# A change to a kernel

A Trainium2 kernel in Tile for eight cores. Each change is traced through the code before it is run; then its result is given, and at the end why.

## The inputs

The reference program's inputs, by name, type and shape, before any split over the cores:

~~~text
x: bfloat16 [2708, 512]
adj: bfloat16 [2708, 2708]
L0_gnn_W: bfloat16 [512, 512]
L0_gnn_b: bfloat16 [512]
L2_gnn_W_sa: bfloat16 [512, 512]
L2_gnn_a_sa: bfloat16 [1, 1024]
L2_gnn_W_gcnb: bfloat16 [512, 512]
L2_gnn_b_gcnb: bfloat16 [512]
L2_gnn_Wa: bfloat16 [1, 1024]
L2_gnn_ba: bfloat16 [1]
L2_gnn_Wb: bfloat16 [1, 1024]
L2_gnn_bb: bfloat16 [1]
L3_gnn_weight: bfloat16 [512, 512]
~~~

## The kernel

This version passes the check below.

~~~python
import math
from concourse import bass, mybir
BF = mybir.dt.bfloat16
F16 = mybir.dt.float16
F32 = mybir.dt.float32
A = mybir.AluOpType
AF = mybir.ActivationFunctionType
N = 2708
D = 512
NT = 22
OWN = 339
ROWS = [(0, 128), (128, 128), (256, 83)]
PIECES = [(0, 8), (8, 16), (16, 22)]
E_SHIFT = 64.0
def kt(t):
    return 128 if t < NT - 1 else N - 128 * (NT - 1)
def input_shard_spec():
    return {}
def kernel(tc, ins, outs):
    nc = tc.nc
    x, adj, out = ins["x"], ins["adj"], outs[0]
    groups = [list(range(8))]
    from contextlib import ExitStack
    with ExitStack() as es:
        cpool = es.enter_context(tc.sbuf_pool(name="const", bufs=1))
        wk = es.enter_context(tc.sbuf_pool(name="work", bufs=2))
        pp = es.enter_context(tc.psum_pool(name="ps", bufs=8))
        def const(shape, dt, name):
            return cpool.tile(shape, dt, name=name)
        def bank(dt=F32):
            return pp.tile([128, 512 if dt == F32 else 1024], dt, name="bank", tag="bank")
        yg = cpool.tile([128, NT, D], F16, name="yg", tag="yg")
        x1g = const([128, NT, D], F16, "x1g")
        x2g = const([128, NT, D], F16, "x2g")
        bag = const([128, NT, D], BF, "bag")
        srg = const([128, NT], F32, "srg")
        ces = ExitStack()
        cc = ces.enter_context(
            tc.collective(
                replica_groups=groups,
                shared_outs=[yg[:], x1g[:], x2g[:], bag[:], srg[:]],
                sems=15,
            )
        )
        sem_i = [0]
        E = mybir.EngineType
        es.enter_context(tc.manual_schedule(engines={E.PE, E.DVE, E.Activation, E.Pool, E.SP}))
        def gather(dst, src, p, width):
            nonlocal cc
            sem = cc.sems[sem_i[0]]
            sem_i[0] += 1
            t0, t1 = PIECES[p]
            def v(ap3):
                return ap3
            if p < 2:
                d = dst[:, t0:t1, :] if width > 1 else dst[:, t0:t1]
                pat = "R (c q) f -> S (q R) c f" if width > 1 else "R (c q) f -> S (q R) (c f)"
                inc = cc.remote_dma_broadcast_einops(d, src[:], remote_sem=sem, repeat=pat, sizes={"q": 16})
                cc.wait_inc(sem, inc, acquire=[d])
            else:
                d1 = dst[:, t0 : t1 - 1, :] if width > 1 else dst[:, t0 : t1 - 1]
                d2 = dst[0:24, t1 - 1, :] if width > 1 else dst[0:24, t1 - 1 : t1]
                pat = "R (c q) f -> S (q R) c f" if width > 1 else "R (c q) f -> S (q R) (c f)"
                inc = cc.remote_dma_broadcast_einops(d1, src[0:80], remote_sem=sem, repeat=pat, sizes={"q": 16})
                inc += cc.remote_dma_broadcast_einops(
                    d2, src[80:83], remote_sem=sem, repeat="R q f -> S (q R) f"
                )
                cc.wait_inc(sem, inc, acquire=[d1, d2])
        warm = const([128, 1], F32, "warm")
        w0n = cpool.tile([128, 4, D], BF, name="w0n", tag="wn")
        nc.scalar.dma_start(out=w0n[:], in_=ins["L0_gnn_W"][:].rearrange("(t p) f -> p t f", p=128))
        pid = nc.sync.partition_id()
        pid = nc.s_assert_within(nc.sync.snap(pid), 0, 7)
        lrow = nc.s_assert_within(nc.sync.snap(pid - (pid // 4) * 4 + 2704), 2704, 2707)
        av = adj[0:2704, :].rearrange("(m r) f -> r m f", r=8)
        xv = x[0:2704, :].rearrange("(m r) f -> r m f", r=8)
        natall = cpool.tile([128, 3, N], BF, name="natall", tag="nat")
        nat = [natall[:, i, :] for i in range(3)]
        xo = [cpool.tile([128, D], BF, name=f"xo{i}", tag=f"xo{i}") for i in range(3)]
        for i, (o, n) in enumerate(ROWS):
            m = min(n, 338 - o)
            if i < 2:
                nc.sync.dma_start(out=xo[i][:m], in_=xv[bass.ds(pid, 1), o : o + m, :])
            if i == 1:
                nc.sync.dma_start(out=xo[2][:82], in_=xv[bass.ds(pid, 1), 256:338, :])
                nc.sync.dma_start(out=xo[2][82:83], in_=x[bass.ds(lrow, 1), :])
            nc.sync.dma_start(out=nat[i][:m], in_=av[bass.ds(pid, 1), o : o + m, :])
            if m < n:
                nc.sync.dma_start(out=nat[i][m:n], in_=adj[bass.ds(lrow, 1), :])
        b0b = const([128, D], BF, "b0b")
        nc.sync.dma_start(out=b0b[:], in_=ins["L0_gnn_b"][:].unsqueeze(0).broadcast_to([128, D]))
        nc.vector.memset(warm[:], 0.0)
        nc.scalar.activation(warm[:], warm[:], AF.Exp)
        identb = const([128, 128], BF, "identb")
        nc.gpsimd.memset(identb[:], 0.0)
        nc.gpsimd.affine_select(
            out=identb[:], in_=identb[:], pattern=[[-1, 128]], compare_op=A.not_equal, fill=1.0, base=0,
            channel_multiplier=1,
        )
        onesh = const([128, 128], F16, "onesh")
        nc.vector.memset(onesh[:], 1.0)
        ones16 = const([128, 1], F16, "ones16")
        nc.vector.memset(ones16[:], 16.0)
        nhalf = const([128, 1], F32, "nhalf")
        nc.gpsimd.memset(nhalf[:], -0.5)
        nc.vector.memset(srg[:], 0.0)
        adjT = const([128, NT, OWN], BF, "adjT")
        nc.vector.memset(adjT[:, NT - 1, :], 0.0)
        def zt():
            return wk.tile([128, D], F32, name="z", tag="z", bufs=4)
        def small(name, w=1):
            return wk.tile([128, w], F32, name=name, tag=name, bufs=4)
        def rpow(dst, src):
            nc.gpsimd.tensor_tensor(dst, src, nhalf[: src.shape[0]], A.pow)
        def w_transposes(wn, wt, func):
            for h in range(2):
                pb = bank(BF)
                for k in range(2):
                    f = 2 * h + k
                    for o in range(4):
                        c = k * 512 + o * 128
                        nc.tensor.transpose(pb[:, c : c + 128], wn[:, o, f * 128 : f * 128 + 128], identb[:])
                nc.scalar.activation(wt[:, 2 * h : 2 * h + 2, :], pb[:].rearrange("p (a b) -> p a b", a=2), func)
        pbw = bank()
        for _ in range(7):
            nc.tensor.matmul(
                pbw[:], onesh[:], onesh[:].unsqueeze(1).broadcast_to([128, 4, 128]), start=True, stop=True
            )
        w0t = cpool.tile([128, 4, D], BF, name="w0t", tag="wt")
        incT = const([128, NT, OWN], F16, "incT")
        scr = incT[:, 0:8, :].rearrange("p a b -> p (a b)")[:, 0:N]
        rs3 = const([128, 3], F32, "rs3")
        d3 = const([128, 3], F32, "d3")
        c3 = const([128, 3], F32, "c3")
        nc.vector.memset(c3[:], 1.0)
        nc.vector.memset(rs3[:], 1.0)
        dd = [d3[:, i : i + 1] for i in range(3)]
        ys = [cpool.tile([128, D], F16, name=f"ys{i}", tag=f"ys{i}") for i in range(3)]
        xT = cpool.tile([128, 4, OWN], BF, name="xT", tag="xT")
        act_copy, dve_copy = nc.scalar.copy, nc.vector.tensor_copy
        def nat_transposes(i, a, b, eng):
            o, n = ROWS[i]
            pb = bank(BF)
            for t in range(a, b):
                k = kt(t)
                c = (t - a) * 128
                nc.tensor.transpose(pb[:k, c : c + n], nat[i][:n, 128 * t : 128 * t + k], identb[:n, :n])
            pv = pb[:].rearrange("p (a b) -> p a b", a=8)
            full = min(b, NT - 1)
            eng(adjT[:, a:full, o : o + n], pv[:, : full - a, :n])
            if b == NT:
                eng(adjT[: kt(b - 1), b - 1, o : o + n], pv[: kt(b - 1), b - 1 - a, :n])
        def count(i):
            n = ROWS[i][1]
            nc.vector.tensor_scalar(scr[:n], nat[i][:n], 0.0, 0.0, A.is_gt, A.add, accum_out=c3[:n, i : i + 1])
        def row_sum(i):
            n = ROWS[i][1]
            nc.vector.tensor_scalar(scr[:n], nat[i][:n], 1.0, 1.0, A.mult, A.add, accum_out=rs3[:n, i : i + 1])
            rpow(dd[i][:n], rs3[:n, i : i + 1])
        def x_transposes(i, eng):
            o, n = ROWS[i]
            pb = bank(BF)
            for f in range(4):
                nc.tensor.transpose(pb[:, f * 128 : f * 128 + n], xo[i][:n, f * 128 : f * 128 + 128], identb[:n, :n])
            eng(xT[:, :, o : o + n], pb[:, 0:512].rearrange("p (a b) -> p a b", a=4)[:, :, 0:n])
        yacc = [None] * 3
        def y_matmul(i):
            o, n = ROWS[i]
            yacc[i] = bank()
            for f in range(4):
                nc.tensor.matmul(yacc[i][:n], xT[:, f, o : o + n], w0t[:, f, :], start=f == 0, stop=f == 3)
        def y_out(i):
            n = ROWS[i][1]
            nc.scalar.activation(ys[i][:n], yacc[i][:n], AF.Identity, scale=dd[i][:n])
            gather(yg, ys[i], i, D)
        for h, eng in ((0, act_copy), (1, dve_copy)):
            pb = bank(BF)
            for k in range(2):
                f = 2 * h + k
                for o in range(4):
                    c = k * 512 + o * 128
                    nc.tensor.transpose(pb[:, c : c + 128], w0n[:, o, f * 128 : f * 128 + 128], identb[:])
            eng(w0t[:, 2 * h : 2 * h + 2, :], pb[:].rearrange("p (a b) -> p a b", a=2))
        x_transposes(0, act_copy)
        y_matmul(0)
        row_sum(0)
        x_transposes(1, act_copy)
        x_transposes(2, act_copy)
        y_out(0)
        nat_transposes(0, 0, 8, act_copy)
        row_sum(1)
        nat_transposes(0, 8, 16, dve_copy)
        y_matmul(1)
        nat_transposes(0, 16, 22, act_copy)
        y_out(1)
        nat_transposes(1, 0, 8, dve_copy)
        y_matmul(2)
        row_sum(2)
        nat_transposes(1, 8, 16, act_copy)
        nat_transposes(1, 16, 22, dve_copy)
        y_out(2)
        acc0 = [bank() for _ in range(3)]
        def part_rows(acc, w, rhs, i, p):
            o, n = ROWS[i]
            for t in range(*PIECES[p]):
                k = kt(t)
                nc.tensor.matmul(acc[:n], w[:k, t, o : o + n], rhs[:k, t, :], start=t == 0, stop=t == NT - 1)
        part_rows(acc0[0], adjT, yg, 0, 0)
        nat_transposes(2, 0, 8, act_copy)
        count(0)
        count(1)
        nat_transposes(2, 8, 16, dve_copy)
        nat_transposes(2, 16, 22, act_copy)
        part_rows(acc0[1], adjT, yg, 1, 0)
        junk = const([1, 8], F16, "junk")
        nc.sync.dma_start(out=junk[:], in_=ys[2][0:1, 0:8])
        alb = const([128, 2, D], BF, "alb")
        nc.sync.dma_start(
            out=alb[:],
            in_=ins["L2_gnn_a_sa"][:].rearrange("a (k f) -> a k f", k=2).broadcast_to([128, 2, D]),
        )
        wsa = const([128, 4, D], BF, "wsa")
        nc.sync.dma_start(out=wsa[:], in_=ins["L2_gnn_W_sa"][:].rearrange("(t p) f -> p t f", p=128))
        wg = const([128, 4, D], BF, "wg")
        nc.sync.dma_start(out=wg[:], in_=ins["L2_gnn_W_gcnb"][:].rearrange("(t p) f -> p t f", p=128))
        w3n = cpool.tile([128, 4, D], BF, name="w3n", tag="wn")
        nc.sync.dma_start(out=w3n[:], in_=ins["L3_gnn_weight"][:].rearrange("(t p) f -> p t f", p=128))
        wab1 = const([128, 4, 2], BF, "wab1")
        wab2 = const([128, 2, D], BF, "wab2")
        bab = const([128, 2], BF, "bab")
        bgb = const([128, D], BF, "bgb")
        nc.sync.dma_start(out=bgb[:], in_=ins["L2_gnn_b_gcnb"][:].unsqueeze(0).broadcast_to([128, D]))
        for k, (w, b) in enumerate([("L2_gnn_Wa", "L2_gnn_ba"), ("L2_gnn_Wb", "L2_gnn_bb")]):
            with nc.allow_non_contiguous_dma(reason="small weight column"):
                nc.sync.dma_start(
                    out=wab1[:, :, k], in_=ins[w][0, 0:D].rearrange("(t p) -> p t", p=128)
                )
            nc.sync.dma_start(out=wab2[:, k, :], in_=ins[w][:, D : 2 * D].broadcast_to([128, D]))
            nc.sync.dma_start(out=bab[:, k : k + 1], in_=ins[b][:].unsqueeze(0).broadcast_to([128, 1]))
        def stats(z, n):
            st = small("st", 6)
            mv = small("mv", 2)
            nc.vector.bn_stats(st[:n], z[:n])
            nc.vector.bn_aggr(mv[:n], st[:n])
            return mv
        def rstd_of(mv, n):
            ve = small("ve")
            rs = small("rs")
            nc.vector.tensor_scalar(ve[:n], mv[:n, 1:2], 1e-5, None, A.add)
            rpow(rs[:n], ve[:n])
            return rs
        part_rows(acc0[0], adjT, yg, 0, 1)
        part_rows(acc0[0], adjT, yg, 0, 2)
        h3 = const([128, 3], F32, "h3")
        id3 = const([128, 3], F32, "id3")
        ideg = [id3[:, i : i + 1] for i in range(3)]
        hb = const([128, OWN], F16, "hb")
        pre = [cpool.tile([128, D], F32, name=f"pre{i}", tag=f"pre{i}") for i in range(3)]
        def pre_row(i):
            n = ROWS[i][1]
            nc.gpsimd.tensor_tensor(pre[i][:n], xo[i][:n], b0b[:n], A.add)
        def pre_row2(i):
            n = ROWS[i][1]
            dy = zt()
            nc.scalar.activation(dy[:n], ys[i][:n], AF.Identity, scale=dd[i][:n])
            nc.gpsimd.tensor_tensor(pre[i][:n], pre[i][:n], dy[:n], A.add)
        def inc_mask(a, b):
            s = (slice(None), slice(a, b), slice(None))
            nc.vector.tensor_scalar(incT[s], adjT[s], 0.0, None, A.is_gt)
        def inc_mul(a, b):
            s = (slice(None), slice(a, b), slice(None))
            nc.vector.tensor_tensor(
                incT[s], incT[s], hb[:].unsqueeze(1).broadcast_to([128, b - a, OWN]), A.mult
            )
        def inc_add(a, b):
            s = (slice(None), slice(a, b), slice(None))
            nc.vector.tensor_tensor(incT[s], incT[s], adjT[s], A.add)
        count(2)
        for i in range(3):
            pre_row(i)
        pre_row2(0)
        cm = const([128, 3], F32, "cm")
        nc.vector.tensor_scalar(cm[:], c3[:], 1e-24, None, A.max)
        nc.gpsimd.tensor_tensor(h3[:], cm[:], nhalf[:].broadcast_to([128, 3]), A.pow)
        inc_mask(0, 8)
        hc = const([128, 3], F32, "hc")
        nc.vector.tensor_scalar(hc[:], h3[:], 60000.0, None, A.min)
        pbh = bank()
        for i, (o, n) in enumerate(ROWS):
            dg = wk.tile([128, 128], F16, name="dgh", tag="dgh", bufs=8)
            nc.vector.tensor_scalar(dg[:n, :n], identb[:n, :n], hc[:n, i : i + 1], None, A.mult)
            nc.tensor.matmul(pbh[:, o : o + n], onesh[:n, :], dg[:n, :n], start=True, stop=True)
        nc.scalar.copy(hb[:], pbh[:, :OWN])
        inc_mask(8, 22)
        pre_row2(1)
        pre_row2(2)
        x1 = [cpool.tile([128, D], F16, name=f"x1_{i}", tag=f"x1_{i}") for i in range(3)]
        vcol = const([128, 4, 2], F32, "vcol")
        vb = const([128, 2, D], F16, "vb")
        def v_product(f, k):
            pr = wk.tile([128, D], F32, name="vprod", tag="vprod", bufs=2)
            nc.gpsimd.tensor_tensor(pr[:], wsa[:, f, :], alb[:, k, :], A.mult)
            nc.scalar.activation(pr[:], pr[:], AF.Copy, accum_out=vcol[:, f, k : k + 1])
        def l0_end(i, fill):
            n = ROWS[i][1]
            z = zt()
            nc.vector.scalar_tensor_tensor(z[:n], acc0[i][:n], dd[i][:n], pre[i][:n], A.mult, A.add)
            mv = stats(z, n)
            rs = rstd_of(mv, n)
            fill()
            nc.vector.tensor_scalar(x1[i][:n], z[:n], mv[:n, 0:1], rs[:n], A.subtract, A.mult)
            gather(x1g, x1[i], i, D)
        inc_mul(0, 4)
        l0_end(0, lambda: inc_mul(4, 7))
        inc_mul(7, 8)
        inc_add(0, 4)
        part_rows(acc0[1], adjT, yg, 1, 1)
        part_rows(acc0[1], adjT, yg, 1, 2)
        v_product(0, 1)
        v_product(1, 1)
        l0_end(1, lambda: inc_add(4, 7))
        inc_add(7, 8)
        inc_mul(8, 16)
        for f, k in ((2, 1), (3, 1), (0, 0), (1, 0)):
            v_product(f, k)
        inc_add(8, 12)
        for p in range(3):
            part_rows(acc0[2], adjT, yg, 2, p)
        l0_end(2, lambda: inc_add(12, 15))
        inc_add(15, 16)
        inc_mul(16, 22)
        inc_add(16, 22)
        v_product(2, 0)
        v_product(3, 0)
        dg1 = const([128, 3], F32, "dg1")
        nc.vector.tensor_tensor(dg1[:], c3[:], h3[:], A.mult)
        nc.vector.scalar_tensor_tensor(dg1[:], rs3[:], -1.0, dg1[:], A.add, A.add)
        nc.vector.reciprocal(id3[:], dg1[:])
        scr2 = const([128, D], F16, "scr2")
        x2 = [const([128, D], F16, f"x2_{i}") for i in range(3)]
        sl = [const([128, 1], F16, f"sl{i}") for i in range(3)]
        sr = [const([128, 1], F32, f"sr{i}") for i in range(3)]
        slb = const([128, OWN], F16, "slb")
        cl = [const([128, 1], F32, f"cl{i}") for i in range(3)]
        xd = [const([128, 2], F32, f"xd{i}") for i in range(3)]
        acc1 = [bank() for _ in range(3)]
        def dot(i, row, dst):
            n = ROWS[i][1]
            nc.vector.scalar_tensor_tensor(scr2[:n], x2[i][:n], 1.0, row[:n], A.mult, A.mult, accum_out=dst)
        def l1_end(i, fill=None):
            n = ROWS[i][1]
            z = zt()
            nc.vector.scalar_tensor_tensor(z[:n], acc1[i][:n], ideg[i][:n], x1[i][:n], A.mult, A.add)
            mv = stats(z, n)
            rs = rstd_of(mv, n)
            if fill:
                fill()
            nc.vector.tensor_scalar(x2[i][:n], z[:n], mv[:n, 0:1], rs[:n], A.subtract, A.mult)
            gather(x2g, x2[i], i, D)
            dot(i, vb[:, 1, :], sr[i][:n])
            gather(srg, sr[i], i, 1)
        diag = {}
        def l1_sl(i):
            n = ROWS[i][1]
            dot(i, vb[:, 0, :], sl[i][:n])
            dg = wk.tile([128, 128], F16, name="dgs", tag="dgs", bufs=3)
            slf = small("slf")
            nc.vector.tensor_copy(slf[:n], sl[i][:n])
            nc.vector.tensor_scalar(dg[:n, :n], identb[:n, :n], slf[:n], None, A.mult)
            diag[i] = dg
            nc.scalar.activation(cl[i][:n], sl[i][:n], AF.Exp, scale=-0.01)
        def l1_xd(i, k):
            n = ROWS[i][1]
            xdr = small("xdr")
            dot(i, wab2[:, k, :], xdr[:n])
            nc.vector.tensor_scalar(xd[i][:n, k : k + 1], xdr[:n], bab[:n, k : k + 1], 0.5, A.add, A.mult)
        mnz = cpool.tile([128, NT, OWN], F16, name="mnz", tag="nat")
        def mnz_part(a, b):
            nc.vector.tensor_scalar(mnz[:, a:b, :], adjT[:, a:b, :], 0.0, None, A.not_equal)
        part_rows(acc1[0], incT, x1g, 0, 0)
        part_rows(acc1[0], incT, x1g, 0, 1)
        part_rows(acc1[1], incT, x1g, 1, 0)
        part_rows(acc1[0], incT, x1g, 0, 2)
        for k in (1, 0):
            pb = bank()
            for f in range(4):
                dg = wk.tile([128, 128], F16, name="dgh", tag="dgh", bufs=8)
                nc.gpsimd.tensor_tensor(dg[:], identb[:], vcol[:, f, k : k + 1].broadcast_to([128, 128]), A.mult)
                nc.tensor.matmul(pb[:, f * 128 : f * 128 + 128], onesh[:], dg[:], start=True, stop=True)
            nc.scalar.copy(vb[:, k, :], pb[:])
        l1_end(0, lambda: mnz_part(0, 8))
        part_rows(acc1[1], incT, x1g, 1, 1)
        part_rows(acc1[1], incT, x1g, 1, 2)
        l1_sl(0)
        l1_end(1, lambda: mnz_part(8, 15))
        l1_sl(1)
        for p in range(3):
            part_rows(acc1[2], incT, x1g, 2, p)
        l1_end(2, lambda: mnz_part(15, 22))
        l1_sl(2)
        gacc = [bank() for _ in range(4)]
        GT = cpool.tile([128, 4, OWN], F16, name="GT", tag="GT")
        def g_part(f, p):
            for t in range(*PIECES[p]):
                k = kt(t)
                nc.tensor.matmul(
                    gacc[f][:, :OWN], x2g[:k, t, f * 128 : f * 128 + 128], adjT[:k, t, :],
                    start=t == 0, stop=t == NT - 1,
                )
        for f in range(4):
            g_part(f, 0)
        pbs = bank()
        for i, (o, n) in enumerate(ROWS):
            nc.tensor.matmul(pbs[:, o : o + n], onesh[:n, :], diag[i][:n, :n], start=True, stop=True)
        nc.scalar.copy(slb[:], pbs[:, :OWN])
        eT = incT
        srs = const([128, NT], F32, "srs")
        es2 = const([128, 2, OWN], F32, "es2")
        def e_shift(p):
            a, b = PIECES[p]
            nc.vector.tensor_scalar(srs[:, a:b], srg[:, a:b], -0.01, math.log(E_SHIFT), A.mult, A.add)
        def e_pair(t0):
            for t in (t0, t0 + 1):
                k = kt(t)
                u = wk.tile([128, OWN], F16, name="u", tag="u", bufs=6)
                nc.vector.tensor_scalar(u[:k], slb[:k], srg[:k, t : t + 1], 0.0, A.add, A.max)
                nc.scalar.activation(eT[:k, t, :], u[:k], AF.Exp, bias=srs[:k, t : t + 1], scale=-0.99)
        def e_mask(t0):
            s = (slice(None), slice(t0, t0 + 2), slice(None))
            if t0 + 2 < NT:
                nc.vector.tensor_tensor(eT[s], eT[s], mnz[s], A.mult)
            else:
                for t in (t0, t0 + 1):
                    k = kt(t)
                    nc.vector.tensor_tensor(eT[:k, t, :], eT[:k, t, :], mnz[:k, t, :], A.mult)
            if t0 == 0:
                nc.gpsimd.tensor_copy(es2[:], eT[s])
            else:
                nc.gpsimd.tensor_tensor(es2[:], es2[:], eT[s], A.add)
        def gt_out(f):
            nc.vector.tensor_copy(GT[:, f, :], gacc[f][:, :OWN])
        e_shift(0)
        e_pair(0)
        e_pair(2)
        e_mask(0)
        e_pair(4)
        e_mask(2)
        e_pair(6)
        e_mask(4)
        for f in range(4):
            g_part(f, 1)
        e_shift(1)
        e_pair(8)
        e_mask(6)
        e_pair(10)
        e_mask(8)
        e_pair(12)
        e_mask(10)
        e_pair(14)
        for f in range(4):
            g_part(f, 2)
        gt_out(0)
        e_shift(2)
        e_pair(16)
        e_mask(12)
        gt_out(1)
        e_pair(18)
        gt_out(2)
        e_pair(20)
        gt_out(3)
        e_mask(14)
        e_mask(16)
        e_mask(18)
        e_mask(20)
        bwt = cpool.tile([128, 4, D], BF, name="bwt", tag="wt")
        tb = [cpool.tile([128, D], F32, name=f"tb{i}", tag=f"pre{i}") for i in range(3)]
        aa = [const([128, 2], F32, f"aa{i}") for i in range(3)]
        ET = cpool.tile([128, 4, OWN], F16, name="ET", tag="xT")
        x3 = [cpool.tile([128, D], F16, name=f"x3_{i}", tag=f"ys{i}") for i in range(3)]
        bas = [cpool.tile([128, D], BF, name=f"bas{i}", tag=f"x1_{i}") for i in range(3)]
        xb = [None] * 3
        pbb = bank()
        def l2_b(i):
            o, n = ROWS[i]
            for f in range(4):
                nc.tensor.matmul(
                    pbb[:n, 2 * i : 2 * i + 2], GT[:, f, o : o + n], wab1[:, f, :], start=f == 0, stop=f == 3
                )
            xb[i] = bank()
            for f in range(4):
                nc.tensor.matmul(xb[i][:n], GT[:, f, o : o + n], wg[:, f, :], start=f == 0, stop=f == 3)
            nc.scalar.copy(tb[i][:n], xb[i][:n])
        def l2_gates():
            for i in range(3):
                n = ROWS[i][1]
                for k in range(2):
                    nc.scalar.activation(
                        aa[i][:n, k : k + 1], pbb[:n, 2 * i + k : 2 * i + k + 1], AF.Tanh,
                        bias=xd[i][:n, k : k + 1], scale=0.5,
                    )
                nc.vector.tensor_scalar(aa[i][:n], aa[i][:n], 0.5, 0.5, A.mult, A.add)
            for i in range(3):
                n = ROWS[i][1]
                bga = zt()
                nc.scalar.activation(bga[:n], bgb[:n], AF.Identity, scale=aa[i][:n, 1:2])
                nc.vector.scalar_tensor_tensor(tb[i][:n], tb[i][:n], aa[i][:n, 1:2], bga[:n], A.mult, A.add)
        for i in range(3):
            l2_b(i)
        eshb = wk.tile([128, 1024], F16, name="esh", tag="vprod", bufs=2)
        esh = eshb[:, 0 : 2 * OWN].rearrange("p (a b) -> p a b", a=2)
        def e_sums(i):
            o, n = ROWS[i]
            esb = bank()
            for h in range(2):
                nc.tensor.matmul(esb[:n, 0:1], esh[:, h, o : o + n], ones16[:], start=h == 0, stop=h == 1)
            s1 = small("s1")
            nc.vector.tensor_scalar(s1[:n], esb[:n, 0:1], cl[i][:n], 1e-5 * E_SHIFT, A.mult, A.add)
            nc.vector.reciprocal(s1[:n], s1[:n])
            nc.vector.tensor_scalar(s1[:n], s1[:n], cl[i][:n], aa[i][:n, 0:1], A.mult, A.mult)
            return s1
        s1s = [None] * 3
        def e_rows(o, n):
            for f in range(4):
                acc = bank()
                for t in range(NT):
                    k = kt(t)
                    nc.tensor.matmul(
                        acc[:, :n], x2g[:k, t, f * 128 : f * 128 + 128], eT[:k, t, o : o + n],
                        start=t == 0, stop=t == NT - 1,
                    )
                nc.scalar.copy(ET[:, f, o : o + n], acc[:, :n])
                if o == 0 and f == 0:
                    for i in range(3):
                        for k in range(2):
                            l1_xd(i, k)
                    l2_gates()
                    nc.vector.tensor_scalar(esh, es2[:], 0.0625, None, A.mult)
        vv = [None] * 3
        zz = [None] * 3
        def l2_mm(i):
            o, n = ROWS[i]
            xa = bank()
            for f in range(4):
                nc.tensor.matmul(xa[:n], ET[:, f, o : o + n], wsa[:, f, :], start=f == 0, stop=f == 3)
            vv[i] = zt()
            s1 = s1s[i]
            nc.vector.scalar_tensor_tensor(vv[i][:n], xa[:n], s1[:n], tb[i][:n], A.mult, A.add)
            nc.scalar.activation(vv[i][:n], vv[i][:n], AF.Tanh, scale=0.5)
        def l2_end(i):
            o, n = ROWS[i]
            z = vv[i]
            nc.vector.scalar_tensor_tensor(z[:n], z[:n], 0.5, x2[i][:n], A.mult, A.add)
            mv = stats(z, n)
            nc.vector.tensor_scalar(bas[i][:n], z[:n], mv[:n, 0:1], None, A.is_gt)
            gather(bag, bas[i], i, D)
            zz[i] = (z, mv)
        def l2_norm(i):
            n = ROWS[i][1]
            z, mv = zz[i]
            rs = rstd_of(mv, n)
            nc.vector.tensor_scalar(x3[i][:n], z[:n], mv[:n, 0:1], rs[:n], A.subtract, A.mult)
        e_rows(0, 256)
        for i in range(3):
            s1s[i] = e_sums(i)
        l2_mm(0)
        l2_mm(1)
        e_rows(256, 83)
        l2_end(0)
        l2_end(1)
        l2_mm(2)
        l2_norm(0)
        l2_end(2)
        l2_norm(1)
        l2_norm(2)
        w_transposes(w3n, bwt, AF.Sign)
        ces.close()
        outg = cpool.tile([128, NT, D], BF, name="outg", tag="yg")
        cc = es.enter_context(
            tc.collective(replica_groups=groups, shared_outs=[outg[:]], sems=3, stream="out")
        )
        sem_i[0] = 0
        BT = cpool.tile([128, 4, OWN], F16, name="BT", tag="GT")
        accs = {}
        def l3_part(i, pieces):
            for f in range(4):
                l3_f(i, f, pieces)
        def l3_f(i, f, pieces):
                o, n = ROWS[i]
                if (i, f) not in accs:
                    accs[i, f] = bank()
                acc = accs[i, f]
                for p in pieces:
                    for t in range(*PIECES[p]):
                        k = kt(t)
                        nc.tensor.matmul(
                            acc[:, :n], bag[:k, t, f * 128 : f * 128 + 128], adjT[:k, t, o : o + n],
                            start=t == 0, stop=t == NT - 1,
                        )
                if 2 in pieces:
                    nc.scalar.copy(BT[:, f, o : o + n], acc[:, :n])
        def l3_end(i):
            o, n = ROWS[i]
            ps = bank()
            for f in range(4):
                nc.tensor.matmul(ps[:n], BT[:, f, o : o + n], bwt[:, f, :], start=f == 0, stop=f == 3)
            z = zt()
            nc.vector.scalar_tensor_tensor(z[:n], ps[:n], 0.0, x3[i][:n], A.max, A.add)
            mv = stats(z, n)
            rs = rstd_of(mv, n)
            zo = cpool.tile([128, D], BF, name=f"zo{i}", tag=f"xo{i}")
            nc.vector.tensor_scalar(zo[:n], z[:n], mv[:n, 0:1], rs[:n], A.subtract, A.mult)
            gather(outg, zo, i, D)
            a, b = PIECES[i]
            if i < 2:
                nc.sync.dma_start(
                    out=out[128 * a : 128 * b, :].rearrange("(t p) f -> p t f", p=128), in_=outg[:, a:b, :]
                )
            else:
                nc.sync.dma_start(
                    out=out[128 * a : 128 * (b - 1), :].rearrange("(t p) f -> p t f", p=128),
                    in_=outg[:, a : b - 1, :],
                )
                nc.scalar.dma_start(out=out[128 * (b - 1) : N, :], in_=outg[: kt(b - 1), b - 1, :])
        l3_part(0, [0])
        l3_part(0, [1])
        l3_part(1, [0])
        l3_part(0, [2])
        l3_f(1, 0, [1])
        l3_end(0)
        for f in range(1, 4):
            l3_f(1, f, [1])
        l3_part(1, [2])
        l3_f(2, 0, [0])
        l3_end(1)
        l3_f(2, 0, [1, 2])
        for f in range(1, 4):
            l3_f(2, f, [0, 1, 2])
        l3_end(2)
~~~

## The check

Each version is built for the chip and then run in the instruction-level simulator with its race detector on. The run must end, and the outputs must be finite and agree with the reference within bounds. A version can fail by a data race, a semaphore race, a deadlock, NaN or inf, wrong values, a read of memory that it has not written, or a refusal by the build. The simulator fills memory that was never written with NaN and refuses most reads of bytes that still belong to an earlier tile. Tile gives a tile its slot at its first write; tiles of one tag take their slots in the order in which the code first writes them, while other ready work may be reordered; a deadlock over slots is found when the kernel is built.

## Change 1, to the kernel above

~~~diff
--- before.py
+++ after.py
@@ -90,7 +90,7 @@
         b0b = const([128, D], BF, "b0b")
         nc.sync.dma_start(out=b0b[:], in_=ins["L0_gnn_b"][:].unsqueeze(0).broadcast_to([128, D]))
         nc.vector.memset(warm[:], 0.0)
-        nc.scalar.activation(warm[:], warm[:], AF.Exp)
+        nc.scalar.activation(warm[:], warm[:], AF.Sqrt)
         identb = const([128, 128], BF, "identb")
         nc.gpsimd.memset(identb[:], 0.0)
         nc.gpsimd.affine_select(
@@ -101,6 +101,8 @@
         nc.vector.memset(onesh[:], 1.0)
         ones16 = const([128, 1], F16, "ones16")
         nc.vector.memset(ones16[:], 16.0)
+        eps = const([128, 1], F32, "eps")
+        nc.vector.memset(eps[:], 1e-5)
         nhalf = const([128, 1], F32, "nhalf")
         nc.gpsimd.memset(nhalf[:], -0.5)
         nc.vector.memset(srg[:], 0.0)
@@ -243,6 +245,10 @@
             nc.vector.bn_stats(st[:n], z[:n])
             nc.vector.bn_aggr(mv[:n], st[:n])
             return mv
+        def std_of(mv, n):
+            sd = small("sd")
+            nc.scalar.activation(sd[:n], mv[:n, 1:2], AF.Sqrt, bias=eps[:n])
+            return sd
         def rstd_of(mv, n):
             ve = small("ve")
             rs = small("rs")
@@ -306,8 +312,10 @@
             z = zt()
             nc.vector.scalar_tensor_tensor(z[:n], acc0[i][:n], dd[i][:n], pre[i][:n], A.mult, A.add)
             mv = stats(z, n)
-            rs = rstd_of(mv, n)
+            sd = std_of(mv, n)
             fill()
+            rs = small("rs")
+            nc.vector.reciprocal(rs[:n], sd[:n])
             nc.vector.tensor_scalar(x1[i][:n], z[:n], mv[:n, 0:1], rs[:n], A.subtract, A.mult)
             gather(x1g, x1[i], i, D)
         inc_mul(0, 4)
@@ -352,9 +360,11 @@
             z = zt()
             nc.vector.scalar_tensor_tensor(z[:n], acc1[i][:n], ideg[i][:n], x1[i][:n], A.mult, A.add)
             mv = stats(z, n)
-            rs = rstd_of(mv, n)
+            sd = std_of(mv, n)
             if fill:
                 fill()
+            rs = small("rs")
+            nc.vector.reciprocal(rs[:n], sd[:n])
             nc.vector.tensor_scalar(x2[i][:n], z[:n], mv[:n, 0:1], rs[:n], A.subtract, A.mult)
             gather(x2g, x2[i], i, D)
             dot(i, vb[:, 1, :], sr[i][:n])
@@ -368,7 +378,6 @@
             nc.vector.tensor_copy(slf[:n], sl[i][:n])
             nc.vector.tensor_scalar(dg[:n, :n], identb[:n, :n], slf[:n], None, A.mult)
             diag[i] = dg
-            nc.scalar.activation(cl[i][:n], sl[i][:n], AF.Exp, scale=-0.01)
         def l1_xd(i, k):
             n = ROWS[i][1]
             xdr = small("xdr")
@@ -398,6 +407,7 @@
             part_rows(acc1[2], incT, x1g, 2, p)
         l1_end(2, lambda: mnz_part(15, 22))
         l1_sl(2)
+        nc.scalar.activation(warm[:], warm[:], AF.Exp)
         gacc = [bank() for _ in range(4)]
         GT = cpool.tile([128, 4, OWN], F16, name="GT", tag="GT")
         def g_part(f, p):
@@ -482,13 +492,13 @@
         pbb = bank()
         def l2_b(i):
             o, n = ROWS[i]
+            xb[i] = bank()
+            for f in range(4):
+                nc.tensor.matmul(xb[i][:n], GT[:, f, o : o + n], wg[:, f, :], start=f == 0, stop=f == 3)
             for f in range(4):
                 nc.tensor.matmul(
                     pbb[:n, 2 * i : 2 * i + 2], GT[:, f, o : o + n], wab1[:, f, :], start=f == 0, stop=f == 3
                 )
-            xb[i] = bank()
-            for f in range(4):
-                nc.tensor.matmul(xb[i][:n], GT[:, f, o : o + n], wg[:, f, :], start=f == 0, stop=f == 3)
             nc.scalar.copy(tb[i][:n], xb[i][:n])
         def l2_gates():
             for i in range(3):
@@ -533,6 +543,9 @@
                     for i in range(3):
                         for k in range(2):
                             l1_xd(i, k)
+                    for i in range(3):
+                        m = ROWS[i][1]
+                        nc.scalar.activation(cl[i][:m], sl[i][:m], AF.Exp, scale=-0.01)
                     l2_gates()
                     nc.vector.tensor_scalar(esh, es2[:], 0.0625, None, A.mult)
         vv = [None] * 3
@@ -573,6 +586,7 @@
         l2_norm(1)
         l2_norm(2)
         w_transposes(w3n, bwt, AF.Sign)
+        nc.scalar.activation(warm[:], warm[:], AF.Sqrt)
         ces.close()
         outg = cpool.tile([128, NT, D], BF, name="outg", tag="yg")
         cc = es.enter_context(
@@ -601,12 +615,21 @@
         def l3_end(i):
             o, n = ROWS[i]
             ps = bank()
-            for f in range(4):
-                nc.tensor.matmul(ps[:n], BT[:, f, o : o + n], bwt[:, f, :], start=f == 0, stop=f == 3)
             z = zt()
-            nc.vector.scalar_tensor_tensor(z[:n], ps[:n], 0.0, x3[i][:n], A.max, A.add)
-            mv = stats(z, n)
-            rs = rstd_of(mv, n)
+            st = wk.tile([128, 2, 6], F32, name="st2", tag="st2", bufs=2)
+            mv = small("mv", 2)
+            for h in range(2):
+                c = slice(256 * h, 256 * h + 256)
+                for f in range(4):
+                    nc.tensor.matmul(
+                        ps[:n, c], BT[:, f, o : o + n], bwt[:, f, c], start=f == 0, stop=f == 3
+                    )
+                nc.vector.scalar_tensor_tensor(z[:n, c], ps[:n, c], 0.0, x3[i][:n, c], A.max, A.add)
+                nc.vector.bn_stats(st[:n, h, :], z[:n, c])
+            nc.vector.bn_aggr(mv[:n], st[:n])
+            sd = std_of(mv, n)
+            rs = small("rs")
+            nc.vector.reciprocal(rs[:n], sd[:n])
             zo = cpool.tile([128, D], BF, name=f"zo{i}", tag=f"xo{i}")
             nc.vector.tensor_scalar(zo[:n], z[:n], mv[:n, 0:1], rs[:n], A.subtract, A.mult)
             gather(outg, zo, i, D)
~~~

### Trace

1. The diff, hunk by hunk.
 - Warm-up: `AF.Exp` becomes `AF.Sqrt` on `warm` [128,1].
 - New const `eps` [128,1] F32, memset to 1e-5 on VectorE.
 - New `std_of`: ScalarE Sqrt of `mv[:n,1:2]` with bias `eps`, into small tag `sd` (4 buffers).
 - `l0_end`: `rstd_of` becomes `std_of`, then `fill()`, then a VectorE reciprocal into tag `rs`.
 - `l1_end`: the same.
 - `l1_sl`: the ScalarE Exp that writes `cl[i]` goes away.
 - A warm Exp on `warm` after `l1_sl(2)`.
 - `l2_b`: the `xb[i]` group now precedes the `pbb` group (tag `bank`).
 - `e_rows`: three Exps write `cl` before `l2_gates()`.
 - A warm Sqrt after the Sign transposes.
 - `l3_end`: `ps` is computed in column halves 0:256 and 256:512, with two `bn_stats` into `st2` [128,2,6] (2 buffers), one `bn_aggr`, then `std_of` and a reciprocal.

2. `warm` and `eps`. `nc.vector.memset(warm[:], 0.0)` precedes the first Sqrt: sqrt(0)=0, later exp(0)=1, then sqrt(1)=1. All are finite. `nc.vector.memset(eps[:], 1e-5)` writes all 128 rows long before the first `std_of` reads `eps[:n]`. The bias is a per-partition SBUF operand, which the Trainium skill's ScalarE page gives for ACTIVATE. The Sqrt input is variance plus 1e-5, so it is positive and the reciprocal is at most about 316.

3. Does the ScalarE/VectorE round trip in `l0_end` cycle? For i=0, n=128, VectorE runs the stats, then `inc_mul(4, 7)`, then `nc.vector.reciprocal(rs[:n], sd[:n])`, which needs the ScalarE Sqrt. Ahead of that Sqrt, ScalarE has the `hb` copy and the `pre_row2` activations, whose producers stand earlier in the program. For i=1 ScalarE first has `v_product(0,1)` and `(1,1)`; their Pool products need `wsa` and `alb`, loaded earlier. For i=2 four more such products precede. Every dependency points backward in program order, so no ring forms here.

4. Slots of `sd` and `rs`. Nine `std_of` calls (three in L0, three in L1, three in L3) rotate through four slots. The fifth needs the first `sd`, whose only reader is the reciprocal of `l0_end(0)`, already ahead. `rs` also serves `l2_norm` through `rstd_of`, which still exists. Each `rs` is read by one normalisation before the next four are written. This closes.

5. `cl` moved. Who reads it? `e_sums` uses `cl[i][:n]` twice, and runs after `e_rows(0, 256)`. The new writes sit at `o == 0 and f == 0` in that call, for m = 128, 128, 83, so all rows read are written. `sl[i]` was written by `dot` in `l1_sl` and is not rewritten. The new loop uses `m`, so the argument `n` = 256 survives for f = 1..3. `i` is not needed by the outer loop, and `k` is reassigned from `kt(t)` at the next trip. The Exp precedes `Tanh`, and the ScalarE page puts both in one set, so only speed is at stake.

6. `l2_b` bank order. At i=0 `xb[0]` is now first written before `pbb`. The order is xb0, pbb, xb1, xb2, then four `acc` tiles of `e_rows`, then `esb`. Can a slot wait ring arise with 8 banks? Those eight tiles exhaust one rotation; the ninth, `esb` for i=0, can follow xb0, freed by the copy to `tb[0]`. The tenth can follow `pbb`, freed by `l2_gates`. The gates run after the first `ET` copy, before any `esb`. The two preceding uses, `gacc` and `pbs`, are released by `gt_out` and the `slb` copy, both earlier. No ring.

7. `pbb` accumulation. The three groups write columns 0:2, 2:4, 4:6 in turn, each finished before the next starts. A start clears bits over the bank but not data, as the PSUM page states, so finished columns hold. The `xb` matmuls go to other banks.

8. `l3_end` halves share one 2 KiB bank: 256 F32 is 1024 bytes, so columns 256:512 are bytes 1024 to 2047. Can TensorE start h=1 while VectorE reads `ps[:n, 0:256]`? Such an overlap would be a collision. However, both name the one tile `ps`, and the framework orders any two engines on the same bank of one tensor. The h=1 matmuls therefore follow the h=0 read. The start of h=1 clears only bits, and half 0 has been consumed anyway. The second VectorE read waits for h=1's stop matmul, f=3. `BT` copies stand earlier on ScalarE. There is no cycle: PE h0, VectorE h0, PE h1, VectorE h1, ScalarE Sqrt, VectorE reciprocal.

9. Statistics shape. `st[:n, 0, :]` and `st[:n, 1, :]` both receive six values from 256 elements each, with equal counts; `bn_aggr` reads [n,2,6], twelve written values per row, into `mv` [n,2]. Equal chunks aggregate to the 512-column mean and variance. The Trainium skill does not say whether a three-dimensional input is taken; a contiguous list of 6-tuples is the natural operand. `st2` uses two slots for three calls; the third follows the first's `bn_aggr`.

10. Bank slots in L3. The number and order of `bank()` first writes are unchanged: `ps` for i=0 comes after four `acc(0,f)` are drained by `BT` copies. The halves add no bank.

11. SBUF total per partition, in bytes. Four gathered buffers 90112, `nat` 16248, `adjT` and `incT` 29832, `wn` and `wt` 8192, `xo`/`ys`/`x1`/`x2` 12288, `pre` 6144, `xT`/`GT`/`es2` 8136, `alb`/`wsa`/`wg`/`wab2` 12288, the biases, `vb` and `scr2` 5120, `identb`/`onesh` 512, `hb`/`slb` 1356, `z` 8192, `u` 4068, `dgh`/`dgs` 2816, `vprod` 4096: 209400. Small tiles at 32-byte grains give about 2048, rounding of larger ones about 296: 211744. New: `eps` 32, `sd` 128, `st2` 128, giving 212032. The SBUF page leaves about 208 KiB, about 212,800, so some 800 bytes remain. This is narrow, and it fits.

12. Values. The Sqrt error that the ScalarE page measures (58 ULP) is far below F16 rounding of `x1` and `x2`; the threshold in `l2_end` would flip only rare near-ties.

13. Weighing. No step reached a fault. The riskiest new access is the read of half of `ps` beside the matmuls into its other half, closed by same-bank ordering on the one tile `ps`. The remaining doubt is the small space margin and the three-dimensional `bn_aggr` operand. The forecast is a pass.

Verdict before the run: it passes the check (chance of passing: 84 in 100).

### Result

The version passed the check.

## Why change 1 passed

A near version read memory that it had not written, or went out of bounds:

~~~text
concourse.bass_interp.WorkerFailure: Worker process crashed during simulation: 1 (exit code 1), 2 (exit code 1), 3 (exit code 1), 4 (exit code 1), 5 (exit code 1), 6 (exit code 1), 7 (exit code 1), 8 (exit code 1)
Worker 1 raised RuntimeError: Attempt to read data for sbuf tensor ET_949 (id: 164) accessed memory that's potentially conflicting with
- xT_191 (line 141, id: 32)
(The other workers' errors are in this exception's `raised`, and on stderr.)
~~~

From that version to this one:

~~~diff
--- before.py
+++ after.py
@@ -545,6 +545,6 @@
                             l1_xd(i, k)
                     for i in range(3):
-                        n = ROWS[i][1]
-                        nc.scalar.activation(cl[i][:n], sl[i][:n], AF.Exp, scale=-0.01)
+                        m = ROWS[i][1]
+                        nc.scalar.activation(cl[i][:m], sl[i][:m], AF.Exp, scale=-0.01)
                     l2_gates()
                     nc.vector.tensor_scalar(esh, es2[:], 0.0625, None, A.mult)
~~~

The place that could most easily have broken is the loop added inside `e_rows(o, n)`. It runs once, at `o == 0 and f == 0`, at the end of the first trip; the three trips left still use the argument `n`. `e_rows(0, 256)` must write columns 0:256 of `ET` for all four f through `nc.scalar.copy(ET[:, f, o : o + n], acc[:, :n])`.

`m = ROWS[i][1]` keeps that right: it binds a name that `e_rows` uses nowhere else, so `n` stays 256.

The near version wrote `n = ROWS[i][1]` there. After its last trip (i = 2) n was 83, so for f = 1, 2, 3 the matmuls and the copy covered only columns 0:83. `e_rows(256, 83)` adds 256:339, which leaves 83:256 unwritten.

`ET` has tag `xT`, so those bytes still belonged to `xT`; the message names exactly `ET` against `xT`. It does not name the reading instruction: likely `l2_mm(0)` at f = 1, which reads columns 0:128.

The deciding rules are Python's function scope, from the code, and the simulator's refusal of bytes that belong to an earlier tile, from the message. The `n` inside `l2_gates` and `l1_xd` is local to those functions and harmless. The moved `cl` writes still precede `e_sums`.

The trace in hindsight. Step 5 decided it: "The new loop uses `m`, so the argument `n` = 256 survives for f = 1..3", the very line on which the near version failed. Step 6 is false in "The two preceding uses, `gacc` and `pbs`": by its own rotation of eight, `xb0`, `pbb` and `xb1` follow the two `vb` banks and `acc1[2]`; only the later five follow `gacc` and `pbs`. Those three are read earlier too, so its conclusion stands. The sum of step 11 recounts to 212032 bytes, some 800 under about 212,800. The run settles that the tiles fit, though not the exact total, and that the three-dimensional `bn_aggr` operand, which step 9 took on a guess, is accepted, for the build and simulator only; chip: not run.

To carry over. When a loop is inserted into the body of a function that already loops, check each name it binds against the arguments and variables that later trips still use. Then count the columns that those trips write in a tile sharing a tag with an earlier one.
